# A change to a kernel

A Trainium2 kernel in Tile for eight cores. Each change is traced through the code before it is run; then its result is given, and at the end why.

## The kernel

This version passes the check below.

~~~python
import numpy as np
import concourse.bass as bass
from concourse import mybir
from concourse.masks import make_identity
F32 = mybir.dt.float32
BF = mybir.dt.bfloat16
U32 = mybir.dt.uint32
ACT = mybir.ActivationFunctionType
ALU = mybir.AluOpType
EPS = 1e-5
def input_shard_spec():
    core = ("core_a", "core_b", "hbm")
    return {"x": (core, None, None), "ctx_1024": (core, None, None)}
def kernel(tc, ins, outs):
    nc = tc.nc
    out = outs[0]
    groups = [list(range(8))]
    with (
        tc.sbuf_pool(name="const", bufs=1) as cp,
        tc.sbuf_pool(name="work", bufs=2) as wp,
        tc.sbuf_pool(name="ffn", bufs=3) as fp,
        tc.psum_pool(name="ps", bufs=1) as pp,
    ):
        def ps(shape, dt, tag, bufs):
            return pp.tile(shape, dt, name=tag, tag=tag, bufs=bufs)
        x = cp.tile([128, 2, 2, 128], BF, name="x")
        c = cp.tile([128, 2, 2, 128], BF, name="c")
        xin = ins["x"][:, :, :].flatten().rearrange("(h p j d) -> h p j d", h=2, p=128, j=2)
        cin = ins["ctx_1024"][:, :, :].flatten().rearrange("(h p j d) -> h p j d", h=2, p=128, j=2)
        for h in range(2):
            nc.sync.dma_start(out=c[:, h], in_=cin[h])
            nc.scalar.dma_start(out=x[:, h], in_=xin[h])
        prm = cp.tile([128, 4], BF, name="prm")
        for i, k in enumerate(("ln1_g", "ln1_b", "ln2_g", "ln2_b")):
            nc.gpsimd.dma_start(out=prm[:, i:i + 1], in_=ins["L0_xattn_" + k][:].unsqueeze(1))
        gts = cp.tile([128, 2], BF, name="gts")
        for i, k in enumerate(("g_xattn", "g_ffn")):
            nc.gpsimd.dma_start(out=gts[:, i:i + 1], in_=ins[k][:].unsqueeze(0).to_broadcast([128, 1]))
        wq = cp.tile([128, 128], BF, name="wq")
        wk = cp.tile([128, 128], BF, name="wk")
        wv = cp.tile([128, 128], BF, name="wv")
        wfc = cp.tile([128, 128], BF, name="wfc")
        wg = cp.tile([128, 8], BF, name="wg")
        nc.sync.dma_start(out=wk[:], in_=ins["L0_xattn_Wk"][:, :])
        nc.scalar.dma_start(out=wq[:], in_=ins["L0_xattn_Wq"][:, :])
        nc.sync.dma_start(out=wv[:], in_=ins["L0_xattn_Wv"][:, :])
        nc.scalar.dma_start(out=wfc[:], in_=ins["L0_xattn_Wfc"][:, :])
        msk_np = np.zeros((128, 6), np.float32)
        for p in range(128):
            msk_np[p, (p // 8) % 4] = 1.0
            msk_np[p, 4 + (p // 8) % 2] = 1.0
        msk = cp.tile([128, 6], F32, name="msk")
        msk_dram = nc.inline_tensor(msk_np)
        nc.sync.dma_start(out=msk[:], in_=msk_dram[:, :])
        nc.scalar.dma_start(out=wg[:], in_=ins["L0_ffn_Wg"][:, :])
        w1 = cp.tile([128, 9, 256], BF, name="w1")
        w3 = cp.tile([128, 9, 256], BF, name="w3")
        w2 = cp.tile([128, 9, 2, 128], BF, name="w2")
        nc.sync.dma_start(out=w1[:, 8], in_=ins["L0_ffn_Ws1"][:, :])
        nc.sync.dma_start(out=w3[:, 8], in_=ins["L0_ffn_Ws3"][:, :])
        nc.sync.dma_start(out=w2[:, 8], in_=ins["L0_ffn_Ws2"].rearrange("(p c) d -> p c d", c=2))
        for e0 in (0, 4):
            nc.sync.dma_start(out=w1[:, e0:e0 + 4], in_=ins["L0_ffn_We1"][e0:e0 + 4].rearrange("e d f -> d e f"))
            nc.sync.dma_start(out=w3[:, e0:e0 + 4], in_=ins["L0_ffn_We3"][e0:e0 + 4].rearrange("e d f -> d e f"))
            nc.sync.dma_start(out=w2[:, e0:e0 + 4], in_=ins["L0_ffn_We2"][e0:e0 + 4].rearrange("e (p c) d -> p e c d", c=2))
        ident = cp.tile([128, 128], BF, name="ident")
        make_identity(nc, ident[:])
        neghalf = cp.tile([128, 4], F32, name="neghalf")
        nc.gpsimd.memset(neghalf[:], -0.5)
        ebase = cp.tile([128, 16], F32, name="ebase")
        nc.gpsimd.memset(ebase[:], float(np.e))
        iota = cp.tile([128, 8], F32, name="iota")
        nc.gpsimd.iota(iota[:], [[1, 8]], base=0, channel_multiplier=0, allow_small_or_imprecise_dtypes=True)
        vbd = cp.tile([128, 4, 8, 2, 17], BF, name="vbd")
        nc.gpsimd.memset(vbd[:], 0.0)
        nc.gpsimd.memset(vbd[0:64, :, :, 0, 16:17], 1.0)
        nc.gpsimd.memset(vbd[64:128, :, :, 1, 16:17], 1.0)
        prmf = cp.tile([128, 4], F32, name="prmf")
        nc.vector.tensor_copy(out=prmf[:], in_=prm[:])
        tg = cp.tile([128, 2], F32, name="tg")
        nc.scalar.activation(out=tg[:], in_=gts[:], func=ACT.Tanh)
        tg3 = cp.tile([128, 1], F32, name="tg3")
        nc.vector.tensor_scalar(out=tg3[:], in0=tg[:, 1:2], scalar1=3.0, scalar2=None, op0=ALU.mult) if False else \
            nc.vector.tensor_scalar(out=tg3[:], in0=tg[:, 1:2], scalar1=1.0 / 3.0, scalar2=None, op0=ALU.mult)
        wfm = cp.tile([128, 2, 128], BF, name="wfm")
        for i in range(2):
            nc.gpsimd.tensor_scalar(out=wfm[:, i], in0=wfc[:], scalar1=msk[:, 4 + i:5 + i], scalar2=None, op0=ALU.mult)
        def ln_stats(src, n, a, b, tag):
            st = wp.tile([128, n, 6], F32, name="st" + tag)
            mv = wp.tile([128, n, 2], F32, name="mv" + tag)
            rs = wp.tile([128, n], F32, name="rs" + tag)
            for i in range(n):
                nc.vector.bn_stats(out=st[:, i], in_=src(i))
                nc.vector.bn_aggr(out=mv[:, i], in_=st[:, i])
            ve = wp.tile([128, n], F32, name="ve" + tag)
            nc.gpsimd.tensor_scalar(out=ve[:], in0=mv[:, :, 1], scalar1=a, scalar2=b, op0=ALU.mult, op1=ALU.add)
            nc.gpsimd.tensor_tensor(out=rs[:], in0=ve[:], in1=neghalf[:, 0:n], op=ALU.pow)
            return mv, rs
        sT = cp.tile([128, 8, 64], BF, name="sT")
        tT = cp.tile([128, 8, 64], BF, name="tT")
        for (src, dstT, gi, a, b, tag) in ((c, sT, 0, 1.0, EPS, "c"), (x, tT, 2, 1.0 + EPS, EPS * EPS, "x")):
            mv, rs = ln_stats(lambda i: src[:, i // 2, i % 2], 4, a, b, tag)
            z = wp.tile([128, 4, 128], BF, name="z" + tag)
            zT = ps([128, 4, 128], BF, "m", 3)
            for i in range(4):
                nc.vector.tensor_scalar(out=z[:, i], in0=src[:, i // 2, i % 2], scalar1=mv[:, i, 0:1], scalar2=rs[:, i:i + 1],
                                        op0=ALU.subtract, op1=ALU.mult)
                nc.tensor.transpose(zT[:, i], z[:, i], ident[:])
            for h in range(2):
                iv = zT[:, 2 * h:2 * h + 2].rearrange("d j (b q) -> d b j q", b=4)
                ov = dstT[:, 4 * h:4 * h + 4].rearrange("d b (j q) -> d b j q", j=2)
                nc.vector.tensor_scalar(out=ov, in0=iv, scalar1=prmf[:, gi:gi + 1], scalar2=prmf[:, gi + 1:gi + 2],
                                        op0=ALU.mult, op1=ALU.add)
        kT = cp.tile([128, 8, 64], BF, name="kT")
        kps = ps([128, 512], F32, "m", 3)
        nc.tensor.matmul(kps[:], wk[:], sT[:].rearrange("d b q -> d (b q)"), start=True, stop=True)
        nc.scalar.copy(out=kT[:].rearrange("d b q -> d (b q)"), in_=kps[:])
        vps = ps([128, 4, 128], F32, "m", 3)
        for pr in range(4):
            nc.tensor.matmul(vps[:, pr], sT[:, 2 * pr:2 * pr + 2].rearrange("d b q -> d (b q)"), wv[:], start=True, stop=True)
        for bp in range(2):
            nc.vector.tensor_copy(out=vbd[64 * bp:64 * bp + 64, :, :, bp, 0:16],
                                  in_=vps[64 * bp:64 * bp + 64].rearrange("k r (h w) -> k r h w", h=8))
        qps = ps([128, 512], F32, "m", 3)
        nc.tensor.matmul(qps[:], wq[:], tT[:].rearrange("d b q -> d (b q)"), start=True, stop=True)
        qr = cp.tile([128, 512], BF, name="qr")
        nc.scalar.copy(out=qr[:], in_=qps[:])
        qm = cp.tile([128, 4, 8, 64], BF, name="qm")
        for j in range(4):
            nc.vector.tensor_scalar(out=qm[:, j].rearrange("d b q -> d (b q)"), in0=qr[:], scalar1=msk[:, j:j + 1],
                                    scalar2=None, op0=ALU.mult)
        SCALE = 8 ** -0.5
        Es = []
        for h in range(2):
            E = wp.tile([128, 4, 2, 4, 64], BF, name="E")
            sps = [ps([128, 2, 4, 64], F32, "s", 4) for _ in range(4)]
            for pr in range(2):
                for bp in range(2):
                    for g in range(4):
                        b = 4 * h + 2 * pr + bp
                        nc.tensor.matmul(sps[g][64 * bp:64 * bp + 64, pr], kT[32 * g:32 * g + 32, b],
                                         qm[32 * g:32 * g + 32, :, b], start=True, stop=True)
            for g in range(4):
                nc.scalar.activation(out=E[:, g], in_=sps[g][:], func=ACT.Exp, scale=SCALE)
            Es.append(E)
        acc_of, x1_of = [], []
        z2T_of, w_of = [], []
        for h in range(2):
            E = Es[h]
            On = wp.tile([128, 2, 2, 8, 16], BF, name="On")
            OTp = ps([128, 4, 128], BF, "m", 3)
            for pr in range(2):
                O = ps([128, 8, 2, 17], F32, "m", 3)
                for hp in range(8):
                    g, jj = hp // 2, 2 * (hp % 2)
                    nc.tensor.matmul(O[:, hp], E[:, g, pr, jj:jj + 2].rearrange("k j q -> k (j q)"),
                                     vbd[:, 2 * h + pr, hp].rearrange("k b w -> k (b w)"), start=True, stop=True)
                rec = wp.tile([128, 8, 2], F32, name="rec")
                nc.vector.reciprocal(out=rec[:], in_=O[:, :, :, 16])
                nc.vector.tensor_tensor(out=On[:, pr].rearrange("k b h w -> k h b w"), in0=O[:, :, :, 0:16],
                                        in1=rec[:].unsqueeze(3).to_broadcast([128, 8, 2, 16]), op=ALU.mult)
                for bp in range(2):
                    nc.tensor.transpose(OTp[:, 2 * pr + bp], On[:, pr, bp].rearrange("k h w -> k (h w)"), ident[:])
            OT = wp.tile([128, 4, 4, 32], BF, name="OT")
            nc.scalar.copy(out=OT[:], in_=OTp[:].rearrange("d b (i q) -> d i b q", i=4))
            y = ps([128, 2, 128], F32, "m", 3)
            for j in range(2):
                for i in range(2):
                    nc.tensor.matmul(y[:, j], OT[:, 2 * i + j].rearrange("d b q -> d (b q)"), wfm[:, i], start=(i == 0), stop=(i == 1))
            x1 = wp.tile([128, 2, 128], F32, name="x1")
            nc.vector.scalar_tensor_tensor(out=x1[:], in0=y[:], scalar=tg[:, 0:1], in1=x[:, h], op0=ALU.mult, op1=ALU.add)
            mv, rs = ln_stats(lambda i: x1[:, i], 2, 1.0, EPS, "f")
            z2 = wp.tile([128, 2, 128], BF, name="z2")
            zTp = ps([128, 2, 128], BF, "m", 3)
            for j in range(2):
                nc.vector.tensor_scalar(out=z2[:, j], in0=x1[:, j], scalar1=mv[:, j, 0:1], scalar2=rs[:, j:j + 1],
                                        op0=ALU.subtract, op1=ALU.mult)
                nc.tensor.transpose(zTp[:, j], z2[:, j], ident[:])
            z2T = wp.tile([128, 2, 128], BF, name="z2T")
            nc.vector.tensor_copy(out=z2T[:], in_=zTp[:])
            lg = ps([128, 2, 8], F32, "m", 3)
            for j in range(2):
                nc.tensor.matmul(lg[:, j], z2T[:, j], wg[:], start=True, stop=True)
            nl = wp.tile([128, 16], F32, name="nl")
            nc.vector.tensor_scalar(out=nl[:], in0=lg[:].rearrange("p j e -> p (j e)"), scalar1=-1.0, scalar2=None, op0=ALU.mult)
            gt = wp.tile([128, 2, 8], F32, name="gt")
            ex = wp.tile([128, 16], F32, name="ex")
            nc.gpsimd.tensor_tensor(out=ex[:], in0=ebase[:], in1=nl[:], op=ALU.pow)
            nc.gpsimd.tensor_scalar(out=ex[:], in0=ex[:], scalar1=1.0, scalar2=None, op0=ALU.add)
            nc.vector.reciprocal(out=gt[:].rearrange("p j e -> p (j e)"), in_=ex[:])
            mx = wp.tile([128, 2, 8], F32, name="mx")
            ix = wp.tile([128, 2, 8], U32, name="ix")
            ixf = wp.tile([128, 2, 8], F32, name="ixf")
            for j in range(2):
                nc.vector.max_with_indices(mx[:, j], ix[:, j], gt[:, j])
            nc.vector.tensor_copy(out=ixf[:], in_=ix[:])
            den = wp.tile([128, 2, 1], F32, name="den")
            nc.vector.tensor_tensor(out=den[:], in0=mx[:, :, 0:1], in1=mx[:, :, 1:2], op=ALU.add)
            nc.vector.reciprocal(out=den[:], in_=den[:])
            wts = wp.tile([128, 2, 2], F32, name="wts")
            nc.vector.tensor_tensor(out=wts[:], in0=mx[:, :, 0:2], in1=den[:].to_broadcast([128, 2, 2]), op=ALU.mult)
            oh = wp.tile([128, 2, 2, 8], F32, name="oh")
            w = wp.tile([128, 2, 8], BF, name="w")
            for j in range(2):
                for i in range(2):
                    nc.vector.tensor_scalar(out=oh[:, j, i], in0=iota[:], scalar1=ixf[:, j, i:i + 1], scalar2=wts[:, j, i:i + 1],
                                            op0=ALU.is_equal, op1=ALU.mult)
            nc.vector.tensor_tensor(out=w[:], in0=oh[:, :, 0], in1=oh[:, :, 1], op=ALU.add)
            x1_of.append(x1); z2T_of.append(z2T); w_of.append(w)
        every = cp.tile([128, 2, 8, 256], BF, name="every")
        for h in range(2):
            x1, z2T, w = x1_of[h], z2T_of[h], w_of[h]
            z2f = z2T[:].rearrange("d j p -> d (j p)")
            xw = wp.tile([128, 8, 256], BF, name="xw")
            for e in range(0, 8, 2):
                wb = ps([128, 2, 2, 128], F32, "m", 3)
                for ee in range(2):
                    for j in range(2):
                        nc.tensor.matmul(wb[:, ee, j], w[:, j, e + ee:e + ee + 1].to_broadcast([128, 128]), ident[:], start=True, stop=True)
                nc.vector.tensor_tensor(out=xw[:, e:e + 2], in0=z2f.unsqueeze(1).to_broadcast([128, 2, 256]),
                                        in1=wb[:].rearrange("p e j q -> p e (j q)"), op=ALU.mult)
            acc = ps([128, 2, 128], F32, "acc", 1)
            order = [8] + list(range(8))
            for n, e in enumerate(order):
                h1 = ps([128, 2, 256], F32, "s", 4)
                h3 = ps([128, 2, 256], F32, "s", 4)
                for f in range(2):
                    nc.tensor.matmul(h1[:, f], w1[:, e, f::2], z2f, start=True, stop=True)
                src = z2f if e == 8 else xw[:, e]
                for f in range(2):
                    nc.tensor.matmul(h3[:, f], w3[:, e, f::2], src, start=True, stop=True)
                sl = fp.tile([128, 2, 256], BF, name="sl")
                nc.scalar.activation(out=sl[:], in_=h1[:], func=ACT.Silu)
                hh = fp.tile([128, 2, 2, 128], BF, name="hh")
                nc.vector.tensor_tensor(out=hh[:].rearrange("p f j q -> p f (j q)"), in0=sl[:], in1=h3[:], op=ALU.mult)
                for f in range(2):
                    for j in range(2):
                        nc.tensor.matmul(acc[:, j], hh[:, f, j], w2[:, e, f], start=(n == 0 and f == 0 and j == 0),
                                         stop=(n == 8 and f == 1), skip_group_check=True)
            mine = wp.tile([128, 256], BF, name="mine")
            nc.vector.scalar_tensor_tensor(out=mine[:], in0=acc[:].rearrange("p j d -> p (j d)"), scalar=tg3[:, 0:1],
                                           in1=x1[:].rearrange("p j d -> p (j d)"), op0=ALU.mult, op1=ALU.add)
            with tc.collective(replica_groups=groups, shared_outs=[every[:, h]], sems=1) as cc:
                (recv,) = cc.sems
                inc = cc.remote_dma_broadcast_einops(every[:, h], mine[:], remote_sem=recv, repeat="R p f -> S p R f")
                cc.wait_inc(recv, inc, acquire=[every[:, h]])
            ov = out[:, :, :].flatten().rearrange("(r h p f) -> h p r f", r=8, h=2, p=128)
            nc.sync.dma_start(out=ov[h], in_=every[:, h])
~~~

## The check

Each version is built for the chip and then run in the instruction-level simulator with its race detector on. The run must end, and the outputs must be finite and agree with the reference within bounds. A version can fail by a data race, a semaphore race, a deadlock, NaN or inf, wrong values, a read of memory that it has not written, or a refusal by the build. The simulator fills memory that was never written with NaN and refuses most reads of bytes that still belong to an earlier tile. Tile gives a tile its slot at its first write; tiles of one tag take their slots in the order in which the code first writes them, while other ready work may be reordered; a deadlock over slots is found when the kernel is built. The race detector takes semaphore waits and drains, with what follows from them, as order. Queue order serves between TensorE's matmuls and transposes, except in the row-tile case below; on another engine it does not order a compute instruction's write after an earlier compute instruction's read, whatever the distance. It also counts as data races, when nothing orders them, two engines on one PSUM bank and 32-partition quadrant, reads included; two matmuls from different row tiles of one tiling mode into one bank and quadrant; and two Pool instructions in which different Q7 cores both read or both write the same 16 partitions, the cores being counted from each operand's start partition. A wait on an engine's compute instruction covers its earlier compute instructions. Most reads of SBUF or PSUM bytes last written under another tensor's name are refused, padding included.

## Change 1, to the kernel above

~~~diff
--- before.py
+++ after.py
@@ -1,9 +1,9 @@
 import numpy as np
 import concourse.bass as bass
 from concourse import mybir
-from concourse.masks import make_identity
 F32 = mybir.dt.float32
 BF = mybir.dt.bfloat16
+HF = mybir.dt.float16
 U32 = mybir.dt.uint32
 ACT = mybir.ActivationFunctionType
 ALU = mybir.AluOpType
@@ -25,26 +25,24 @@
             return pp.tile(shape, dt, name=tag, tag=tag, bufs=bufs)
         x = cp.tile([128, 2, 2, 128], BF, name="x")
         c = cp.tile([128, 2, 2, 128], BF, name="c")
-        xin = ins["x"][:, :, :].flatten().rearrange("(h p j d) -> h p j d", h=2, p=128, j=2)
-        cin = ins["ctx_1024"][:, :, :].flatten().rearrange("(h p j d) -> h p j d", h=2, p=128, j=2)
-        for h in range(2):
-            nc.sync.dma_start(out=c[:, h], in_=cin[h])
-            nc.scalar.dma_start(out=x[:, h], in_=xin[h])
+        nc.sync.dma_start(out=c[:], in_=ins["ctx_1024"][:, :, :].flatten().rearrange("(h p j d) -> p h j d", h=2, p=128, j=2))
+        nc.scalar.dma_start(out=x[:], in_=ins["x"][:, :, :].flatten().rearrange("(h p j d) -> p h j d", h=2, p=128, j=2))
+        nc.scalar.preload_act_table_set("natural_log_exp_and_others")
         prm = cp.tile([128, 4], BF, name="prm")
         for i, k in enumerate(("ln1_g", "ln1_b", "ln2_g", "ln2_b")):
             nc.gpsimd.dma_start(out=prm[:, i:i + 1], in_=ins["L0_xattn_" + k][:].unsqueeze(1))
         gts = cp.tile([128, 2], BF, name="gts")
-        for i, k in enumerate(("g_xattn", "g_ffn")):
-            nc.gpsimd.dma_start(out=gts[:, i:i + 1], in_=ins[k][:].unsqueeze(0).to_broadcast([128, 1]))
         wq = cp.tile([128, 128], BF, name="wq")
         wk = cp.tile([128, 128], BF, name="wk")
         wv = cp.tile([128, 128], BF, name="wv")
         wfc = cp.tile([128, 128], BF, name="wfc")
         wg = cp.tile([128, 8], BF, name="wg")
+        idn = np.eye(128, dtype=np.float16)
+        ident = cp.tile([128, 128], HF, name="ident")
+        ident_dram = nc.inline_tensor(idn)
+        nc.sync.dma_start(out=ident[:], in_=ident_dram[:, :])
         nc.sync.dma_start(out=wk[:], in_=ins["L0_xattn_Wk"][:, :])
-        nc.scalar.dma_start(out=wq[:], in_=ins["L0_xattn_Wq"][:, :])
-        nc.sync.dma_start(out=wv[:], in_=ins["L0_xattn_Wv"][:, :])
-        nc.scalar.dma_start(out=wfc[:], in_=ins["L0_xattn_Wfc"][:, :])
+        nc.sync.dma_start(out=wq[:], in_=ins["L0_xattn_Wq"][:, :])
         msk_np = np.zeros((128, 6), np.float32)
         for p in range(128):
             msk_np[p, (p // 8) % 4] = 1.0
@@ -52,103 +50,110 @@
         msk = cp.tile([128, 6], F32, name="msk")
         msk_dram = nc.inline_tensor(msk_np)
         nc.sync.dma_start(out=msk[:], in_=msk_dram[:, :])
-        nc.scalar.dma_start(out=wg[:], in_=ins["L0_ffn_Wg"][:, :])
+        nc.sync.dma_start(out=wv[:], in_=ins["L0_xattn_Wv"][:, :])
+        nc.sync.dma_start(out=wfc[:], in_=ins["L0_xattn_Wfc"][:, :])
         w1 = cp.tile([128, 9, 256], BF, name="w1")
         w3 = cp.tile([128, 9, 256], BF, name="w3")
         w2 = cp.tile([128, 9, 2, 128], BF, name="w2")
         nc.sync.dma_start(out=w1[:, 8], in_=ins["L0_ffn_Ws1"][:, :])
         nc.sync.dma_start(out=w3[:, 8], in_=ins["L0_ffn_Ws3"][:, :])
+        nc.sync.dma_start(out=wg[:], in_=ins["L0_ffn_Wg"][:, :])
+        for i, k in enumerate(("g_xattn", "g_ffn")):
+            nc.sync.dma_start(out=gts[:, i:i + 1], in_=ins[k][:].unsqueeze(0).to_broadcast([128, 1]))
         nc.sync.dma_start(out=w2[:, 8], in_=ins["L0_ffn_Ws2"].rearrange("(p c) d -> p c d", c=2))
         for e0 in (0, 4):
             nc.sync.dma_start(out=w1[:, e0:e0 + 4], in_=ins["L0_ffn_We1"][e0:e0 + 4].rearrange("e d f -> d e f"))
             nc.sync.dma_start(out=w3[:, e0:e0 + 4], in_=ins["L0_ffn_We3"][e0:e0 + 4].rearrange("e d f -> d e f"))
             nc.sync.dma_start(out=w2[:, e0:e0 + 4], in_=ins["L0_ffn_We2"][e0:e0 + 4].rearrange("e (p c) d -> p e c d", c=2))
-        ident = cp.tile([128, 128], BF, name="ident")
-        make_identity(nc, ident[:])
-        neghalf = cp.tile([128, 4], F32, name="neghalf")
+        cst = cp.tile([128, 2], F32, name="cst")
+        nc.vector.memset(cst[:, 0:1], EPS)
+        nc.vector.memset(cst[:, 1:2], EPS * EPS)
+        neghalf = cp.tile([128, 2], F32, name="neghalf")
         nc.gpsimd.memset(neghalf[:], -0.5)
-        ebase = cp.tile([128, 16], F32, name="ebase")
-        nc.gpsimd.memset(ebase[:], float(np.e))
         iota = cp.tile([128, 8], F32, name="iota")
         nc.gpsimd.iota(iota[:], [[1, 8]], base=0, channel_multiplier=0, allow_small_or_imprecise_dtypes=True)
-        vbd = cp.tile([128, 4, 8, 2, 17], BF, name="vbd")
+        vbd = cp.tile([128, 4, 8, 2, 17], HF, name="vbd")
         nc.gpsimd.memset(vbd[:], 0.0)
         nc.gpsimd.memset(vbd[0:64, :, :, 0, 16:17], 1.0)
         nc.gpsimd.memset(vbd[64:128, :, :, 1, 16:17], 1.0)
         prmf = cp.tile([128, 4], F32, name="prmf")
-        nc.vector.tensor_copy(out=prmf[:], in_=prm[:])
-        tg = cp.tile([128, 2], F32, name="tg")
-        nc.scalar.activation(out=tg[:], in_=gts[:], func=ACT.Tanh)
-        tg3 = cp.tile([128, 1], F32, name="tg3")
-        nc.vector.tensor_scalar(out=tg3[:], in0=tg[:, 1:2], scalar1=3.0, scalar2=None, op0=ALU.mult) if False else \
-            nc.vector.tensor_scalar(out=tg3[:], in0=tg[:, 1:2], scalar1=1.0 / 3.0, scalar2=None, op0=ALU.mult)
+        nc.gpsimd.tensor_copy(out=prmf[:], in_=prm[:])
         wfm = cp.tile([128, 2, 128], BF, name="wfm")
         for i in range(2):
             nc.gpsimd.tensor_scalar(out=wfm[:, i], in0=wfc[:], scalar1=msk[:, 4 + i:5 + i], scalar2=None, op0=ALU.mult)
-        def ln_stats(src, n, a, b, tag):
-            st = wp.tile([128, n, 6], F32, name="st" + tag)
-            mv = wp.tile([128, n, 2], F32, name="mv" + tag)
-            rs = wp.tile([128, n], F32, name="rs" + tag)
-            for i in range(n):
-                nc.vector.bn_stats(out=st[:, i], in_=src(i))
-                nc.vector.bn_aggr(out=mv[:, i], in_=st[:, i])
-            ve = wp.tile([128, n], F32, name="ve" + tag)
-            nc.gpsimd.tensor_scalar(out=ve[:], in0=mv[:, :, 1], scalar1=a, scalar2=b, op0=ALU.mult, op1=ALU.add)
-            nc.gpsimd.tensor_tensor(out=rs[:], in0=ve[:], in1=neghalf[:, 0:n], op=ALU.pow)
-            return mv, rs
-        sT = cp.tile([128, 8, 64], BF, name="sT")
-        tT = cp.tile([128, 8, 64], BF, name="tT")
-        for (src, dstT, gi, a, b, tag) in ((c, sT, 0, 1.0, EPS, "c"), (x, tT, 2, 1.0 + EPS, EPS * EPS, "x")):
-            mv, rs = ln_stats(lambda i: src[:, i // 2, i % 2], 4, a, b, tag)
-            z = wp.tile([128, 4, 128], BF, name="z" + tag)
-            zT = ps([128, 4, 128], BF, "m", 3)
-            for i in range(4):
-                nc.vector.tensor_scalar(out=z[:, i], in0=src[:, i // 2, i % 2], scalar1=mv[:, i, 0:1], scalar2=rs[:, i:i + 1],
-                                        op0=ALU.subtract, op1=ALU.mult)
-                nc.tensor.transpose(zT[:, i], z[:, i], ident[:])
-            for h in range(2):
-                iv = zT[:, 2 * h:2 * h + 2].rearrange("d j (b q) -> d b j q", b=4)
-                ov = dstT[:, 4 * h:4 * h + 4].rearrange("d b (j q) -> d b j q", j=2)
-                nc.vector.tensor_scalar(out=ov, in0=iv, scalar1=prmf[:, gi:gi + 1], scalar2=prmf[:, gi + 1:gi + 2],
-                                        op0=ALU.mult, op1=ALU.add)
-        kT = cp.tile([128, 8, 64], BF, name="kT")
-        kps = ps([128, 512], F32, "m", 3)
-        nc.tensor.matmul(kps[:], wk[:], sT[:].rearrange("d b q -> d (b q)"), start=True, stop=True)
-        nc.scalar.copy(out=kT[:].rearrange("d b q -> d (b q)"), in_=kps[:])
-        vps = ps([128, 4, 128], F32, "m", 3)
-        for pr in range(4):
-            nc.tensor.matmul(vps[:, pr], sT[:, 2 * pr:2 * pr + 2].rearrange("d b q -> d (b q)"), wv[:], start=True, stop=True)
-        for bp in range(2):
-            nc.vector.tensor_copy(out=vbd[64 * bp:64 * bp + 64, :, :, bp, 0:16],
-                                  in_=vps[64 * bp:64 * bp + 64].rearrange("k r (h w) -> k r h w", h=8))
-        qps = ps([128, 512], F32, "m", 3)
-        nc.tensor.matmul(qps[:], wq[:], tT[:].rearrange("d b q -> d (b q)"), start=True, stop=True)
-        qr = cp.tile([128, 512], BF, name="qr")
-        nc.scalar.copy(out=qr[:], in_=qps[:])
-        qm = cp.tile([128, 4, 8, 64], BF, name="qm")
-        for j in range(4):
-            nc.vector.tensor_scalar(out=qm[:, j].rearrange("d b q -> d (b q)"), in0=qr[:], scalar1=msk[:, j:j + 1],
-                                    scalar2=None, op0=ALU.mult)
+        def stats(dst, st, src):
+            nc.vector.bn_stats(out=st, in_=src)
+            nc.vector.bn_aggr(out=dst, in_=st)
         SCALE = 8 ** -0.5
         Es = []
         for h in range(2):
-            E = wp.tile([128, 4, 2, 4, 64], BF, name="E")
+            st = wp.tile([128, 4, 6], F32, name="st")
+            mv = wp.tile([128, 4, 2], F32, name="mv")
+            lnv = wp.tile([128, 4], F32, name="lnv")
+            rs = wp.tile([128, 4], F32, name="rs")
+            nb = wp.tile([128, 2], F32, name="nb")
+            for i in range(4):
+                stats(mv[:, i], st[:, i], (c, x)[i // 2][:, h, i % 2])
+                if i % 2:
+                    k = i // 2
+                    sl_ = slice(2 * k, 2 * k + 2)
+                    nc.scalar.activation(out=lnv[:, sl_], in_=mv[:, sl_, 1], func=ACT.Ln, scale=(1.0, 1.0 + EPS)[k], bias=cst[:, k:k + 1])
+                    nc.scalar.activation(out=rs[:, sl_], in_=lnv[:, sl_], func=ACT.Exp, scale=-0.5)
+            nc.vector.scalar_tensor_tensor(out=nb[:], in0=mv[:, 0:2, 0], scalar=-1.0, in1=rs[:, 0:2], op0=ALU.mult, op1=ALU.mult)
+            z = wp.tile([128, 4, 128], HF, name="z")
+            zT = [ps([128, 2, 128], HF, "m", 3) for _ in range(2)]
+            for i in range(4):
+                if i < 2:
+                    nc.scalar.activation(out=z[:, i], in_=c[:, h, i], func=ACT.Identity, scale=rs[:, i:i + 1], bias=nb[:, i:i + 1])
+                else:
+                    nc.vector.tensor_scalar(out=z[:, i], in0=x[:, h, i - 2], scalar1=mv[:, i, 0:1], scalar2=rs[:, i:i + 1],
+                                            op0=ALU.subtract, op1=ALU.mult)
+                nc.tensor.transpose(zT[i // 2][:, i % 2], z[:, i], ident[:])
+            sT = wp.tile([128, 4, 64], HF, name="sT")
+            tT = wp.tile([128, 4, 64], HF, name="tT")
+            for k, dst in ((0, sT), (1, tT)):
+                nc.vector.tensor_scalar(out=dst[:].rearrange("d b (j q) -> d b j q", j=2), in0=zT[k][:].rearrange("d j (b q) -> d b j q", b=4),
+                                        scalar1=prmf[:, 2 * k:2 * k + 1], scalar2=prmf[:, 2 * k + 1:2 * k + 2], op0=ALU.mult, op1=ALU.add)
+            kT = wp.tile([128, 4, 64], HF, name="kT")
+            kps = ps([128, 256], F32, "m", 3)
+            nc.tensor.matmul(kps[:], wk[:], sT[:].rearrange("d b q -> d (b q)"), start=True, stop=True)
+            nc.scalar.copy(out=kT[:].rearrange("d b q -> d (b q)"), in_=kps[:])
+            qps = ps([128, 256], F32, "m", 3)
+            nc.tensor.matmul(qps[:], wq[:], tT[:].rearrange("d b q -> d (b q)"), start=True, stop=True)
+            qr = wp.tile([128, 256], HF, name="qr")
+            nc.scalar.copy(out=qr[:], in_=qps[:])
+            qm = wp.tile([128, 4, 4, 64], HF, name="qm")
+            for j in range(4):
+                nc.vector.tensor_scalar(out=qm[:, j].rearrange("d b q -> d (b q)"), in0=qr[:], scalar1=msk[:, j:j + 1],
+                                        scalar2=None, op0=ALU.mult)
+            E = cp.tile([128, 4, 2, 4, 64], BF, name="E%d" % h)
             sps = [ps([128, 2, 4, 64], F32, "s", 4) for _ in range(4)]
-            for pr in range(2):
-                for bp in range(2):
-                    for g in range(4):
-                        b = 4 * h + 2 * pr + bp
+            for g in range(4):
+                for pr in range(2):
+                    for bp in range(2):
+                        b = 2 * pr + bp
                         nc.tensor.matmul(sps[g][64 * bp:64 * bp + 64, pr], kT[32 * g:32 * g + 32, b],
                                          qm[32 * g:32 * g + 32, :, b], start=True, stop=True)
-            for g in range(4):
                 nc.scalar.activation(out=E[:, g], in_=sps[g][:], func=ACT.Exp, scale=SCALE)
+            vps = ps([128, 2, 128], F32, "m", 3)
+            for pr in range(2):
+                nc.tensor.matmul(vps[:, pr], sT[:, 2 * pr:2 * pr + 2].rearrange("d b q -> d (b q)"), wv[:], start=True, stop=True)
+            for bp in range(2):
+                nc.vector.tensor_copy(out=vbd[64 * bp:64 * bp + 64, 2 * h:2 * h + 2, :, bp, 0:16],
+                                      in_=vps[64 * bp:64 * bp + 64].rearrange("k r (h w) -> k r h w", h=8))
             Es.append(E)
-        acc_of, x1_of = [], []
-        z2T_of, w_of = [], []
+        tg = cp.tile([128, 2], F32, name="tg")
+        nc.scalar.activation(out=tg[:], in_=gts[:], func=ACT.Exp, scale=2.0)
+        nc.gpsimd.tensor_scalar(out=tg[:], in0=tg[:], scalar1=1.0, scalar2=None, op0=ALU.add)
+        nc.vector.reciprocal(out=tg[:], in_=tg[:])
+        nc.gpsimd.tensor_scalar(out=tg[:], in0=tg[:], scalar1=-2.0, scalar2=1.0, op0=ALU.mult, op1=ALU.add)
+        tg3 = cp.tile([128, 1], F32, name="tg3")
+        nc.gpsimd.tensor_scalar(out=tg3[:], in0=tg[:, 1:2], scalar1=1.0 / 3.0, scalar2=None, op0=ALU.mult)
+        x1_of, z2T_of, w_of = [], [], []
         for h in range(2):
             E = Es[h]
-            On = wp.tile([128, 2, 2, 8, 16], BF, name="On")
-            OTp = ps([128, 4, 128], BF, "m", 3)
+            On = wp.tile([128, 2, 2, 8, 16], HF, name="On")
+            OTp = ps([128, 4, 128], HF, "m", 3)
             for pr in range(2):
                 O = ps([128, 8, 2, 17], F32, "m", 3)
                 for hp in range(8):
@@ -161,49 +166,60 @@
                                         in1=rec[:].unsqueeze(3).to_broadcast([128, 8, 2, 16]), op=ALU.mult)
                 for bp in range(2):
                     nc.tensor.transpose(OTp[:, 2 * pr + bp], On[:, pr, bp].rearrange("k h w -> k (h w)"), ident[:])
-            OT = wp.tile([128, 4, 4, 32], BF, name="OT")
-            nc.scalar.copy(out=OT[:], in_=OTp[:].rearrange("d b (i q) -> d i b q", i=4))
+            OT = wp.tile([128, 4, 4, 32], HF, name="OT")
+            nc.vector.tensor_copy(out=OT[:], in_=OTp[:].rearrange("d b (i q) -> d i b q", i=4))
             y = ps([128, 2, 128], F32, "m", 3)
             for j in range(2):
                 for i in range(2):
                     nc.tensor.matmul(y[:, j], OT[:, 2 * i + j].rearrange("d b q -> d (b q)"), wfm[:, i], start=(i == 0), stop=(i == 1))
-            x1 = wp.tile([128, 2, 128], F32, name="x1")
+            x1 = cp.tile([128, 2, 128], F32, name="x1%d" % h)
             nc.vector.scalar_tensor_tensor(out=x1[:], in0=y[:], scalar=tg[:, 0:1], in1=x[:, h], op0=ALU.mult, op1=ALU.add)
-            mv, rs = ln_stats(lambda i: x1[:, i], 2, 1.0, EPS, "f")
-            z2 = wp.tile([128, 2, 128], BF, name="z2")
-            zTp = ps([128, 2, 128], BF, "m", 3)
+            st = wp.tile([128, 2, 6], F32, name="st2")
+            mv = wp.tile([128, 2, 2], F32, name="mv2")
+            rs = wp.tile([128, 2], F32, name="rs2")
+            for j in range(2):
+                stats(mv[:, j], st[:, j], x1[:, j])
+            if h == 0:
+                lnv = wp.tile([128, 2], F32, name="lnv2")
+                nc.scalar.activation(out=lnv[:], in_=mv[:, :, 1], func=ACT.Ln, bias=cst[:, 0:1])
+                nc.scalar.activation(out=rs[:], in_=lnv[:], func=ACT.Exp, scale=-0.5)
+            else:
+                ve = wp.tile([128, 2], F32, name="ve")
+                nc.gpsimd.tensor_scalar(out=ve[:], in0=mv[:, :, 1], scalar1=EPS, scalar2=None, op0=ALU.add)
+                nc.gpsimd.tensor_tensor(out=rs[:], in0=ve[:], in1=neghalf[:], op=ALU.pow)
+            z2 = wp.tile([128, 2, 128], HF, name="z2")
+            zTp = ps([128, 2, 128], HF, "m", 3)
             for j in range(2):
                 nc.vector.tensor_scalar(out=z2[:, j], in0=x1[:, j], scalar1=mv[:, j, 0:1], scalar2=rs[:, j:j + 1],
                                         op0=ALU.subtract, op1=ALU.mult)
                 nc.tensor.transpose(zTp[:, j], z2[:, j], ident[:])
-            z2T = wp.tile([128, 2, 128], BF, name="z2T")
+            z2T = cp.tile([128, 2, 128], HF, name="z2T%d" % h)
             nc.vector.tensor_copy(out=z2T[:], in_=zTp[:])
             lg = ps([128, 2, 8], F32, "m", 3)
             for j in range(2):
                 nc.tensor.matmul(lg[:, j], z2T[:, j], wg[:], start=True, stop=True)
-            nl = wp.tile([128, 16], F32, name="nl")
-            nc.vector.tensor_scalar(out=nl[:], in0=lg[:].rearrange("p j e -> p (j e)"), scalar1=-1.0, scalar2=None, op0=ALU.mult)
-            gt = wp.tile([128, 2, 8], F32, name="gt")
-            ex = wp.tile([128, 16], F32, name="ex")
-            nc.gpsimd.tensor_tensor(out=ex[:], in0=ebase[:], in1=nl[:], op=ALU.pow)
-            nc.gpsimd.tensor_scalar(out=ex[:], in0=ex[:], scalar1=1.0, scalar2=None, op0=ALU.add)
-            nc.vector.reciprocal(out=gt[:].rearrange("p j e -> p (j e)"), in_=ex[:])
+            lc = wp.tile([128, 2, 8], F32, name="lc")
+            nc.vector.tensor_scalar(out=lc[:], in0=lg[:], scalar1=1e-30, scalar2=16.64, op0=ALU.add, op1=ALU.min)
             mx = wp.tile([128, 2, 8], F32, name="mx")
             ix = wp.tile([128, 2, 8], U32, name="ix")
-            ixf = wp.tile([128, 2, 8], F32, name="ixf")
-            for j in range(2):
-                nc.vector.max_with_indices(mx[:, j], ix[:, j], gt[:, j])
-            nc.vector.tensor_copy(out=ixf[:], in_=ix[:])
+            for j in range(2):
+                nc.vector.max_with_indices(mx[:, j], ix[:, j], lc[:, j])
+            sg = wp.tile([128, 2, 2], F32, name="sg")
+            nc.scalar.activation(out=sg[:], in_=mx[:, :, 0:2], func=ACT.Silu)
+            ixf = wp.tile([128, 2, 2], F32, name="ixf")
+            nc.vector.tensor_copy(out=ixf[:], in_=ix[:, :, 0:2])
+            rl = wp.tile([128, 2, 2], F32, name="rl")
+            nc.vector.reciprocal(out=rl[:], in_=mx[:, :, 0:2])
+            nc.vector.tensor_tensor(out=sg[:], in0=sg[:], in1=rl[:], op=ALU.mult)
             den = wp.tile([128, 2, 1], F32, name="den")
-            nc.vector.tensor_tensor(out=den[:], in0=mx[:, :, 0:1], in1=mx[:, :, 1:2], op=ALU.add)
+            nc.vector.tensor_tensor(out=den[:], in0=sg[:, :, 0:1], in1=sg[:, :, 1:2], op=ALU.add)
             nc.vector.reciprocal(out=den[:], in_=den[:])
-            wts = wp.tile([128, 2, 2], F32, name="wts")
-            nc.vector.tensor_tensor(out=wts[:], in0=mx[:, :, 0:2], in1=den[:].to_broadcast([128, 2, 2]), op=ALU.mult)
+            nc.vector.tensor_tensor(out=sg[:], in0=sg[:], in1=den[:].to_broadcast([128, 2, 2]), op=ALU.mult)
             oh = wp.tile([128, 2, 2, 8], F32, name="oh")
-            w = wp.tile([128, 2, 8], BF, name="w")
+            w = cp.tile([128, 2, 8], HF, name="wgt%d" % h)
             for j in range(2):
                 for i in range(2):
-                    nc.vector.tensor_scalar(out=oh[:, j, i], in0=iota[:], scalar1=ixf[:, j, i:i + 1], scalar2=wts[:, j, i:i + 1],
+                    nc.vector.tensor_scalar(out=oh[:, j, i], in0=iota[:], scalar1=ixf[:, j, i:i + 1], scalar2=sg[:, j, i:i + 1],
                                             op0=ALU.is_equal, op1=ALU.mult)
             nc.vector.tensor_tensor(out=w[:], in0=oh[:, :, 0], in1=oh[:, :, 1], op=ALU.add)
             x1_of.append(x1); z2T_of.append(z2T); w_of.append(w)
@@ -211,14 +227,7 @@
         for h in range(2):
             x1, z2T, w = x1_of[h], z2T_of[h], w_of[h]
             z2f = z2T[:].rearrange("d j p -> d (j p)")
-            xw = wp.tile([128, 8, 256], BF, name="xw")
-            for e in range(0, 8, 2):
-                wb = ps([128, 2, 2, 128], F32, "m", 3)
-                for ee in range(2):
-                    for j in range(2):
-                        nc.tensor.matmul(wb[:, ee, j], w[:, j, e + ee:e + ee + 1].to_broadcast([128, 128]), ident[:], start=True, stop=True)
-                nc.vector.tensor_tensor(out=xw[:, e:e + 2], in0=z2f.unsqueeze(1).to_broadcast([128, 2, 256]),
-                                        in1=wb[:].rearrange("p e j q -> p e (j q)"), op=ALU.mult)
+            xw = wp.tile([128, 8, 256], HF, name="xw")
             acc = ps([128, 2, 128], F32, "acc", 1)
             order = [8] + list(range(8))
             for n, e in enumerate(order):
@@ -226,11 +235,24 @@
                 h3 = ps([128, 2, 256], F32, "s", 4)
                 for f in range(2):
                     nc.tensor.matmul(h1[:, f], w1[:, e, f::2], z2f, start=True, stop=True)
+                sl = fp.tile([128, 2, 256], BF, name="sl")
+                nc.scalar.activation(out=sl[:], in_=h1[:], func=ACT.Silu)
+                if n in (1, 2, 3, 4):
+                    e2 = 2 * (n - 1)
+                    wb = ps([128, 2, 2, 128], F32, "m", 3)
+                    for ee in range(2):
+                        for j in range(2):
+                            nc.tensor.matmul(wb[:, ee, j], w[:, j, e2 + ee:e2 + ee + 1].to_broadcast([128, 128]), ident[:], start=True, stop=True)
+                    zb = z2f.unsqueeze(1).to_broadcast([128, 2, 256])
+                    if n <= 2:
+                        nc.vector.tensor_tensor(out=xw[:, e2:e2 + 2], in0=zb, in1=wb[:].rearrange("p e j q -> p e (j q)"), op=ALU.mult)
+                    else:
+                        wbs = wp.tile([128, 2, 256], HF, name="wbs")
+                        nc.scalar.copy(out=wbs[:], in_=wb[:].rearrange("p e j q -> p e (j q)"))
+                        nc.gpsimd.tensor_tensor(out=xw[:, e2:e2 + 2], in0=zb, in1=wbs[:], op=ALU.mult)
                 src = z2f if e == 8 else xw[:, e]
                 for f in range(2):
                     nc.tensor.matmul(h3[:, f], w3[:, e, f::2], src, start=True, stop=True)
-                sl = fp.tile([128, 2, 256], BF, name="sl")
-                nc.scalar.activation(out=sl[:], in_=h1[:], func=ACT.Silu)
                 hh = fp.tile([128, 2, 2, 128], BF, name="hh")
                 nc.vector.tensor_tensor(out=hh[:].rearrange("p f j q -> p f (j q)"), in0=sl[:], in1=h3[:], op=ALU.mult)
                 for f in range(2):
~~~

### Trace

1. Hunks in order.
   - Header: `make_identity` goes; `HF` (float16) comes.
   - Loads: `c` and `x` in one DMA each; `preload_act_table_set`; `gts`, `wq`, `wfc`, `wg` move to the sync queue; `ident` is a fp16 inline tensor.
   - Constants: `cst`, `neghalf` [128,2]; `ebase` goes; `vbd` becomes fp16; `prmf` moves to Pool.
   - Front: layer norm, projections and scores run per half, tags "m" and "s"; rstd by Ln and Exp; `E%d` in `cp`.
   - Gates: tanh from Exp.
   - Middle: `x1%d`, `z2T%d`, `wgt%d` in `cp`; the gate uses Silu and a reciprocal.
   - FFN: `wb` is built inside the expert loop, half of it via `wbs` on Pool.

2. Loads. `"(h p j d) -> p h j d"` gives `c[p,h,j,d]` the same element as the old per-half DMAs. Partition is dim 0 on the SBUF side, so the shape is legal. The gates move from gpsimd to sync: would that hide a cast? The Trainium skill says only SWDGE casts in flight. `x`, `wk` and most other tensors already reach BF tiles from sync or scalar, which points to bf16 inputs. The declared gate dtype is not printed; nothing shows it differs.

3. `ident` is float16 at source and tile, so no cast. `nc.scalar.preload_act_table_set(...)` names a shipped set holding exp and ln. The builder method is not printed; no fault can be read from it.

4. Layer norm, h=0. For i=0,1 the source is `c[:, 0, i]`, for i=2,3 `x[:, 0, i-2]`. At i=1, k=0, `sl_` is 0:2, and `lnv` = ln(var+1e-5). At i=3, k=1, `sl_` is 2:4, and the value is ln((1+EPS)·var+EPS²). `cst` columns are EPS and EPS*EPS, written by the two vector memsets. Exp(-0.5·ln) is the old power. `nb` = -mean·rs for columns 0:2, so Identity with scale `rs` and bias `nb` equals (c-mean)·rs. All four columns of `rs` are written before `z` reads them.

5. Transposes: `z` HF, `ident` HF, `zT` HF, so output dtype equals input. Each `zT` tile is 2·128·2 = 512 B in its own bank. Elements are contiguous, even count, so fp16 pairs land on aligned words. The vector read takes d, (b q), j in the old order; `prmf` columns 0,1 for c and 2,3 for x match the old `gi`.

6. Does a mix of fp16 and bf16 matmul operands get refused? `wk` BF with `sT` HF, `E` BF with `vbd` HF, `w1` BF with `z2f` HF. The Trainium skill does not say they must match. Both are 2-byte floats and the code mixes none with fp32. This stays the main unprinted builder condition.

7. Scores. `sps[g]` is 2·4·64·4 = 2048 B, one bank. For g=0: pr 0,1 and bp 0,1 write partitions 0 or 64, all from row tile 0; g=3 likewise from row tile 96 in another bank. Could two row tiles share a bank? Within a half, four tiles hold four "s" slots. For h=1 a slot is freed only after the Exp that reads it, which waits on its matmuls. Each bank therefore has one row tile between semaphores. No group accumulates, so `start=True` clearing bits loses nothing.

8. Values: h=0 writes `vbd[64bp.., 0:2, :, bp, 0:16]`, h=1 slots 2:4; the read `vbd[:, 2*h+pr, hp]` matches. The 17th column comes from the memsets, and Pool-to-vector overlap is a tracked dependency. `prmf` on Pool follows those memsets, on other bytes; it reads `prm`, filled by the four DMAs.

9. Slots. "m"(3)+"s"(4)+"acc"(1) = 8 banks. In the front, "m" goes `zT0, zT1, kps, qps, vps`: `kps` takes slot 3, `qps` needs `zT0` freed by the `sT` write, `vps` needs `zT1` freed by the `tT` write. None needs a later "m" tile. In the middle, `OTp` is held across both `O` tiles in tile() order, but its first write follows the first `O`; at most three are alive, and each `O` is freed by vector reads alone.

10. `cp` has bufs=1, and `E0`, `E1`, `x10`, `x11`, `z2T0`, `z2T1` all live on. Do E0 and E1 share a slot? E0 is read after E1's first write in the code, so with a shared tag that write would have to wait for those reads. They carry separate names through `name="E%d" % h`, the naming `ln_stats` used to separate its tiles, so each has its own slot. Growth is about 8 KiB for the two E tiles plus small ones, far from the limit.

11. Gates: exp(2g), +1, reciprocal, ·(-2)+1 gives 1-2/(e^{2g}+1) = tanh g. `tg3` reads `tg` afterwards; all SBUF, legal on Pool.

12. Router. `lc` = min(l+1e-30, 16.64). Does Silu/l survive l=0? The value is then 1e-30, reciprocal 1e30, product about 0.5: finite. Negative l gives positive sigmoid. Order by logit equals order by sigmoid, and the clamp imitates saturation. `sg` is normalised by its pair sum. `ix[:, :, 0:2]` fills both columns that the comparison reads.

13. FFN loop. n=0 uses expert 8 with `z2f`. n=1 writes `xw[0:2]`, reads 0. n=2 writes 2:4, reads expert 1. n=3 writes 4:6 by Pool, reads 2. n=4 writes 6:8, reads 3. n=8 reads 7. Every slice is written before its read. ScalarE copies PSUM `wb` into `wbs`, so Pool never touches PSUM. `wb` is 2048 B; one "m" slot frees on one read. `h1` is freed by Silu before slots run short, and `hh` order is unchanged.

14. `acc`: only n=0, f=0, j=0 has `start`; later matmuls find bits clear or set as before. fp16 ranges hold normalised data and projections; exponentials stay bf16, so overflow is unlikely, and precision rises. The broadcast tail is untouched.

15. Weighing: no race, unwritten read or slot cycle follows from the code. The riskiest new access is the scores loop with row tiles in reused banks, closed by each `sps[g]` holding only `kT[32 * g:32 * g + 32, b]` and its Exp release. The residual risk is a build refusal on mixed operands or the preload, and after it numerical error. A pass is expected.

Verdict before the run: it passes the check (chance of passing: 77 in 100).

### Result

The version passed the check.

## Why change 1 passed

A near version deadlocked:

~~~text
concourse.bass_interp.DeadlockException: Deadlock detected!
Tile w1_488 (needed by I-493, InstTensorTensor from kernel.py::224) is waiting for a slot of tag 'w1' (without tag= or offset=, a tile's tag is its name) of pool 'const' (bufs=1); all of that tag's slots are held by w1_132.
If the tiles on a line above must be live at the same time, raise bufs= for their tag or give some of them another tag.
Core 0, ins I-682, InstMatmult from kernel.py::245 deadlocked waiting for instruction I-493, InstTensorTensor from kernel.py::224 to complete in instruction I-682
[cut]
~~~

From that version to this one:

~~~diff
--- before.py
+++ after.py
@@ -217,5 +217,5 @@
             nc.vector.tensor_tensor(out=sg[:], in0=sg[:], in1=den[:].to_broadcast([128, 2, 2]), op=ALU.mult)
             oh = wp.tile([128, 2, 2, 8], F32, name="oh")
-            w = cp.tile([128, 2, 8], HF, name="w%d" % h)
+            w = cp.tile([128, 2, 8], HF, name="wgt%d" % h)
             for j in range(2):
                 for i in range(2):
~~~

The easiest place to break was the naming of the new `cp` tiles. Pool `const` has `bufs=1`, and a tile without `tag=` takes its name as tag, as the message states. So a generated name must not equal that of another `cp` tile whose remaining reads wait for the new tile.

The near version used `name="w%d" % h`. For h=1 that is "w1", the name of `w1 = cp.tile([128, 9, 256], BF, name="w1")`. The two tiles then share one slot. By counting the printed diff, the blamed `InstTensorTensor` I-493 is `nc.vector.tensor_tensor(out=w[:], ...)`, which first writes the second "w1" tile. It waits for the weights' slot, held by `w1_132`. The weights are still read by the expert matmuls `nc.tensor.matmul(h1[:, f], w1[:, e, f::2], z2f, ...)` of both halves. Those of h=1 from n=2 on come after the first `wb` matmul that needs the second tile of routing weights: `h1` and `h3` share tag "s", whose tiles are first written in code order, and `h3` of n=1 reads `xw`, which is made from that `wb` (the line of I-682 counts to the `wb` matmul). The slot is never released, so the instructions wait in a cycle.

Here `name="wgt%d" % h` gives "wgt0" and "wgt1". No other `cp` name equals these, nor "E0", "E1", "x10", "x11", "z2T0", "z2T1". Each tile has its own slot, so the middle loop's writes wait for no later read.

On a chip. No chip run of this version is shown, and a pass in the simulator leaves that open.

The trace in hindsight. Step 10 came nearest: it settled separate names for E and listed those of `x1` and `z2T`, but omitted `wgt` and never compared generated names with the fixed names in `cp`, so the collision risk was reached only in part.

Step 10 is false in "Growth is about 8 KiB for the two E tiles": E is 4·2·4·64·2 = 4096 B, and `wp` with `bufs=2` already held 8192 B for it, so moving E to `cp` adds nothing for E. Step 15 put the greatest risk in the scores loop, the mixed operands and the preload, and weighed no tile name; the run of the near version broke at a tile name.

Steps 2, 3 and 6 rested on the unprinted gate dtype, the preload method and mixed fp16 and bf16 operands; the pass settles that the build and simulator accept all three.

To carry over. When a change gives tiles of a `bufs=1` pool names built by a format string, expand each name for every loop value and compare it with all the pool's other tile names. An equal name shares the slot, and deadlocks if a remaining read of the older tile must itself wait for the new one.
